# A change to a kernel

A Trainium2 kernel in raw Bass. Each change is traced through the code before it is run; then its result is given, and at the end why.

## The inputs

From the reference program:

~~~python
kernel_name = 'mk_vit_tower_d4_tok_img256_r4_e3ad93'
~~~

The reference program's inputs, by name, type and shape:

~~~text
x: float32 [4, 64, 64, 64]
L0_tok_norm_w: float32 [64]
L0_tok_norm_b: float32 [64]
L0_tok_fc_w: float32 [1, 64]
L0_tok_fc_b: float32 [1]
L0_attn_W_fx: float32 [512, 64]
L0_attn_b_fx: float32 [512]
L0_attn_W_x: float32 [512, 64]
L0_attn_b_x: float32 [512]
L0_attn_W_slice: float32 [64, 64]
L0_attn_b_slice: float32 [64]
L0_attn_temperature: float32 [1, 8, 1, 1]
L0_attn_hy_in_w: float32 [1168, 512]
L0_attn_hy_conv_w: float32 [640, 3]
L0_attn_hy_conv_b: float32 [640]
L0_attn_hy_dt_bias: float32 [8]
L0_attn_hy_A_log: float32 [8]
L0_attn_hy_D: float32 [8]
L0_attn_hy_fcD_w: float32 [8, 512]
L0_attn_hy_norm_w: float32 [512]
L0_attn_hy_out_w: float32 [512, 512]
L0_attn_out_w: float32 [64, 512]
L0_attn_out_b: float32 [64]
L0_ffn_Wr: float32 [64, 8]
L0_ffn_br: float32 [8]
L0_ffn_W1: float32 [8, 64, 128]
L0_ffn_b1: float32 [8, 128]
L0_ffn_W2: float32 [8, 128, 64]
L0_ffn_b2: float32 [8, 64]
L0_ffn_gamma: float32 [64]
L0_ffn_beta: float32 [64]
L1_attn_ln_w: float32 [2, 64]
L1_attn_ln_b: float32 [2, 64]
L1_attn_in_w: float32 [2, 256, 64]
L1_attn_out_w: float32 [2, 64, 128]
L1_attn_conv_w_f: float32 [2, 128, 4]
L1_attn_conv_b_f: float32 [2, 128]
L1_attn_xproj_w_f: float32 [2, 48, 128]
L1_attn_dt_w_f: float32 [2, 128, 16]
L1_attn_dt_b_f: float32 [2, 128]
L1_attn_A_log_f: float32 [2, 128, 16]
L1_attn_Dp_f: float32 [2, 128]
L1_attn_conv_w_r: float32 [2, 128, 4]
L1_attn_conv_b_r: float32 [2, 128]
L1_attn_xproj_w_r: float32 [2, 48, 128]
L1_attn_dt_w_r: float32 [2, 128, 16]
L1_attn_dt_b_r: float32 [2, 128]
L1_attn_A_log_r: float32 [2, 128, 16]
L1_attn_Dp_r: float32 [2, 128]
L1_attn_normf_w: float32 [64]
L1_attn_normf_b: float32 [64]
L1_ffn_attention_mask: float32 [8, 1, 1, 1024]
L1_ffn_wr: float32 [64, 1]
L1_ffn_br: float32 [1]
L1_ffn_w1: float32 [64, 256]
L1_ffn_b1: float32 [256]
L1_ffn_w2: float32 [256, 64]
L1_ffn_b2: float32 [64]
L2_attn_A: float32 [64]
L2_attn_Bv: float32 [64]
L2_attn_C: float32 [64, 48]
L2_attn_M: float32 [48, 8, 1]
L2_attn_M_phi_plus: float32 [24, 64, 64]
L2_attn_M_phi_minus: float32 [24, 64, 64]
L2_ffn_router_w1: float32 [64, 32]
L2_ffn_router_b1: float32 [32]
L2_ffn_router_w2: float32 [32, 6]
L2_ffn_router_b2: float32 [6]
L2_ffn_expert_w1: float32 [6, 64, 64]
L2_ffn_expert_b1: float32 [6, 64]
L2_ffn_expert_w2: float32 [6, 64, 64]
L2_ffn_expert_b2: float32 [6, 64]
L2_ffn_expert_w3: float32 [6, 64, 64]
L2_ffn_expert_b3: float32 [6, 64]
L3_attn_A_diag: float32 [64]
L3_attn_B: float32 [64, 64, 2]
L3_attn_C: float32 [64, 64, 2]
L3_attn_D: float32 [64]
L3_attn_dt: float32 [64]
L3_ffn_Wq_pk: float32 [64, 512]
L3_ffn_pk_keys: float32 [2, 64, 8, 32]
L3_ffn_Wq: float32 [64, 512]
L3_ffn_keys_table: float32 [32768, 64]
L3_ffn_values_table: float32 [32768, 64]
L3_ffn_Wo: float32 [512, 64]
~~~

## The kernel

This version passes the check below. Parts that the changes do not touch are left out, as marked.

~~~python
from contextlib import ExitStack
import numpy as np
import concourse.bass as bass
from concourse import mybir
ALU = mybir.AluOpType
ACT = mybir.ActivationFunctionType
F32 = mybir.dt.float32
I32 = mybir.dt.int32
U32 = mybir.dt.uint32
AX = mybir.AxisListType.X
P = 128
B, D, SEQ = 4, 64, 2048
# ... lines 13 to 15 left out
CH = 512
# ... lines 17 to 19 left out
class Scope:
# ... lines 21 to 26 left out
    def __exit__(self, *e):
        done = self.ctx.__exit__(*e)
        if self.sems and e[0] is None:
# ... lines 30 to 35 left out
    def sb(self, name, shape, dt=F32):
        return self.ctx.enter_context(self.nc.sbuf_tensor(f"{self.name}_{name}", list(shape), dt))
    def ps(self, name, shape, dt=F32):
        return self.ctx.enter_context(self.nc.psum_tensor(f"{self.name}_{name}", list(shape), dt))
    def sem(self, name, pool_dma=False):
        self.sems.append(self.ctx.enter_context(self.nc.semaphore(f"{self.name}_{name}")))
        if pool_dma:
            self.pool_sems.append(self.sems[-1])
        return self.sems[-1]
# ... lines 45 to 48 left out
def norm_turn(nc, name, h, hn, ident, hT=None, ln=None):
    with Scope(nc, name) as s:
# ... lines 51 to 57 left out
        def _(dve):
# ... lines 59 to 70 left out
            for b in range(B):
                t = slice(b * TPB, (b + 1) * TPB)
                dve.wait_ge(rooted, b + 1)
                dve.reciprocal(rstd[:, t], rstd[:, t])
                dve.drain()
                last = dve.tensor_tensor(hn[:, t, :], hn[:, t, :], bc(rstd[:, t], D), ALU.mult)
                if ln is not None:
# ... lines 78 to 83 left out
        def _(act):
# ... lines 85 to 93 left out
            if hT is not None:
                for c in range(NC):
                    act.wait_ge(turns, c + 1)
                    act.activation(hT[0:D, c * CH:(c + 1) * CH], turned[c % 2][:].rearrange("d a p -> d (a p)"),
                                   ACT.Copy).then_inc(copied, 1)
        if hT is not None:
# ... lines 100 to 112 left out
def pack_cols(spec):
    at, n = {}, 0
    for name, rows, cols in spec:
        at[name] = (rows, n, cols)
        n += cols
    return at, n
# ... lines 119 to 121 left out
def select_top(nc, name, score, keep, k, ones, upper, rank=None):
    cols = score.shape[2]
    with Scope(nc, name) as s:
        trial, key, sign, took = (s.sb(n, [P, B], I32) for n in ("trial", "key", "sign", "took"))
        at = s.sb("at", [P, B, cols])
# ... lines 127 to 133 left out
        n_counts, n_ranks = 33, 1 if rank is None else 2
# ... lines 135 to 146 left out
        def _(dve):
            done = [0]
            def count_where(op, values):
                dve.drain()
                dve.tensor_tensor(at[:], score[:], bc(values.bitcast(F32), cols), op)
                dve.drain()
                dve.tensor_reduce(count[:], at[:], AX, ALU.add).then_inc(counted, 1)
# ... lines 154 to 187 left out
            last = dve.tensor_tensor(keep[:], keep[:], at[:], ALU.add)
            if rank is not None:
# ... lines 190 to 227 left out
def image_scores(nc, A, xt, score, ident):
    rows = A["l0_rows"]
    with Scope(nc, "l0i") as s:
# ... lines 231 to 260 left out
        def _(act):
            for k in range(B * G):
                act.wait_ge(turns, k + 1)
                act.activation(xt[:, 8 * k:8 * k + 8, :], turned[k % 2][:], ACT.Copy).then_inc(copied, 1)
# ... lines 265 to 267 left out
        def _(dve):
# ... lines 269 to 291 left out
            dve.reciprocal(var[:], var[:])
# ... lines 293 to 296 left out
HD, GS, HI = 8, 64, 512
NSTATE, HK = 64, 3
CJ = HI // P
# ... lines 300 to 312 left out
def slice_weights(nc, A, h, ident, ones, swT, rawT):
    with Scope(nc, "pw") as s0:
# ... lines 315 to 317 left out
        with Scope(nc, "pf") as s:
# ... lines 319 to 335 left out
            def _(dve):
# ... lines 337 to 339 left out
                dve.reciprocal(temp[:], temp[:])
# ... lines 341 to 346 left out
        with nc.Fori(0, B) as b:
            with Scope(nc, "pb") as u:
# ... lines 349 to 357 left out
                made, lowered, expd, ready = u.sem("made"), u.sem("lowered"), u.sem("expd"), u.sem("ready")
# ... lines 359 to 399 left out
                def _(act):
                    def fetch(c):
# ... lines 402 to 404 left out
                        act.activation(hTt[0:D, c % 2, :], T[:], ACT.Copy).then_inc(fetched, 1)
                    def keep(t):
                        act.wait_ge(flipped, t + 1)
                        act.activation(swT[:, b, :, t * P:(t + 1) * P], X2[t % 2][:], ACT.Copy).then_inc(kept, 1)
                    act.wait_ge(copied, 1)
                    fetch(0)
                    for t in range(TPB):
# ... lines 412 to 414 left out
                        act.activation(sw[:, t % SRING], sw[:, t % SRING], ACT.Exp).then_inc(expd, 1)
# ... lines 416 to 420 left out
                def _(dve):
# ... lines 422 to 429 left out
                    for t in range(TPB):
                        if t + 1 < TPB:
                            lower(t + 1)
                        dve.wait_ge(expd, t + 1)
                        dve.tensor_reduce(tot[:, t % SRING], sw[:, t % SRING], AX, ALU.add)
                        dve.drain()
                        dve.reciprocal(tot[:, t % SRING], tot[:, t % SRING])
# ... lines 437 to 447 left out
def mixer_inputs(nc, A, ident, rawT, xcv, zs, dt_dram, dA_dram):
    with Scope(nc, "qi") as s0:
        uT = s0.sb("uT", [P, CJ, BL])
        with Scope(nc, "qa") as s:
# ... lines 452 to 456 left out
            loaded, made, scaled, turned = (s.sem(n) for n in ("loaded", "made", "scaled", "turned"))
# ... lines 458 to 462 left out
            def _(pe):
                pe.wait_ge(loaded, 16)
                for b in range(B):
                    if b >= 2:
                        pe.wait_ge(scaled, b - 1)
# ... lines 468 to 471 left out
                for b in range(B):
                    pe.wait_ge(scaled, b + 1)
# ... lines 474 to 478 left out
            def _(dve):
                for b in range(B):
# ... lines 481 to 484 left out
                    dve.reciprocal(den[:], den[:])
                    dve.drain()
                    dve.tensor_tensor(us[:, b, :].rearrange("g (h d) -> g h d", h=HD), U[b % 2][:, :, 0:D], bc(den[:], D),
                                      ALU.mult).then_inc(scaled, 1)
# ... lines 489 to 492 left out
        with Scope(nc, "qp") as s:
# ... lines 494 to 518 left out
            def _(pe):
# ... lines 520 to 523 left out
                for g, m in groups:
                    at = HI + (g * P if g <= CJ else HI + NSTATE)
                    for k in range(CJ):
                        last = pe.matmul(X[0:m, g, :], inw[:, k, at:at + m], uT[:, k, :], start=(k == 0),
# ... lines 528 to 535 left out
            def _(act):
                act.wait_ge(loaded, 48)
                act.wait_ge(made, 1)
                act.activation(dt[:], T[:], ACT.Identity, bias=dpar[:, 0:1]).then_inc(mag, 1)
                act.activation(e[:], T[:], ACT.Abs, bias=dpar[:, 0:1]).then_inc(mag, 1)
                act.wait_ge(mag, 2)
                act.activation(e[:], e[:], ACT.Exp, scale=-1.0).then_inc(mag, 1)
                act.wait_ge(mag, 3)
                act.activation(q[:], e[:], ACT.Ln, bias=1.0).then_inc(mag, 1)
# ... lines 545 to 548 left out
                act.activation(dA[:], dt[:], ACT.Exp, scale=dpar[:, 2:3]).then_inc(mag, 1)
                act.wait_ge(zeroed, 1)
                act.wait_ge(made, 2)
                for g, m in groups:
                    act.activation(pad[0:m, g, :, HK - 1:], X[0:m, g, :].rearrange("p (b l) -> p b l", b=B),
                                   ACT.Copy).then_inc(copied, 1)
                act.wait_ge(made, 3)
                act.activation(zs[:], Z[:], ACT.Silu)
                for g, m in groups:
                    act.wait_ge(convd, g + 1)
                    act.activation(xcv[0:m, g], xcv[0:m, g], ACT.Silu, bias=cpar[0:m, g, HK:HK + 1])
            @block.vector
            def _(dve):
# ... lines 562 to 570 left out
                dve.reciprocal(r[:], r[:])
# ... lines 572 to 585 left out
def mixer_scan(nc, A, ident, xcv, zs, dt_dram, dA_dram, ow):
    with Scope(nc, "qs") as s:
# ... lines 588 to 601 left out
        crossed, mixed, mixer, squared = s.sem("crossed"), s.sem("mixed"), s.sem("mixer"), s.sem("squared")
# ... lines 603 to 607 left out
        def _(sp):
# ... lines 609 to 614 left out
            for b in range(B):
                if b >= 2:
                    sp.wait_ge(mixed, b - 1)
                sp.dma_start(dA[:, b % 2], dA_b[b:b + 1].broadcast_to((GS, 2 * HD, GS))).then_inc(decayed[b % 2], 16)
        @block.tensor
        def _(pe):
            pe.wait_ge(params, 80)
            for b in range(B):
# ... lines 623 to 632 left out
                pe.wait_ge(mixed, b + 1)
# ... lines 634 to 656 left out
        def _(act):
            for b in range(B):
# ... lines 659 to 661 left out
                act.activation(ygT[:, :, b * GS:(b + 1) * GS], G1[:], ACT.Copy).then_inc(copied, 1)
        @block.vector
        def _(dve):
            dve.tensor_copy(eye[:], bm(ident[0:GS, 0:GS], HD))
            dve.wait_ge(params, 80)
            for b in range(B):
# ... lines 668 to 693 left out
                dve.tensor_tensor(mt[:, :, 0:GS - 1], mt[:, :, 0:GS - 1], dec[:, 1, :, 1:GS], ALU.add).then_inc(mixed, 1)
# ... lines 695 to 710 left out
                dve.reciprocal(ms[:], ms[:])
# ... lines 712 to 750 left out
def l0_ffn(nc, A, h, ident, ones, upper, dram):
    with Scope(nc, "l0f") as s0:
# ... lines 753 to 762 left out
        with nc.Fori(0, B) as b:
            with Scope(nc, "l0b") as u:
# ... lines 765 to 772 left out
                fetched, mixed, made, active = u.sem("fetched", pool_dma=True), u.sem("mixed"), u.sem("made"), u.sem("active")
# ... lines 774 to 787 left out
                def _(pe):
# ... lines 789 to 802 left out
                    pe.wait_ge(mixed, 1)
# ... lines 804 to 816 left out
                def _(act):
                    def bias(c):
# ... lines 819 to 821 left out
                        act.activation(yT[:, c % 2, :], Y[c % 2][:], ACT.Identity, bias=b2s[:, 0:1]).then_inc(biased, 1)
                    act.wait_ge(fetched, 32 * K0)
                    act.wait_ge(mixed, 1)
                    for k in range(4 * K0):
# ... lines 826 to 828 left out
                        act.activation(hid[:, k % 2, :], X2[k % 2][:], ACT.Gelu,
                                       bias=w2[:, k % K0, D:D + 1]).then_inc(active, 1)
                        if k % K0 == 0 and k >= K0:
                            bias(k // K0 - 1)
                    bias(3)
                @block.vector
                def _(dve):
# ... lines 836 to 843 left out
                    dve.tensor_tensor(w2m[:], w2[:, :, 0:D], bc(mw[:], D), ALU.mult).then_inc(mixed, 1)
# ... lines 845 to 854 left out
def route(nc, A, hT, ones, ident, chosen, rows1, rows2, par):
    with Scope(nc, "l0r") as s:
        wr, br, sel = s.sb("wr", [D, E0]), s.sb("br", [B, E0]), s.sb("sel", [B, B, P])
        mean, p = s.sb("mean", [D, B]), s.sb("p", [B, E0])
        red, scale, pick = s.sb("red", [B, 2]), s.sb("scale", [B, E0]), s.sb("pick", [B, 2 * K0])
# ... lines 860 to 863 left out
        loaded, meaned, made, ready, expd = (s.sem(n) for n in ("loaded", "meaned", "made", "ready", "expd"))
# ... lines 865 to 889 left out
        def _(act):
            for i in range(2):
                act.wait_ge(ready, i + 1)
                act.activation(p[:], p[:], ACT.Exp, accum_out=red[:, 1:2]).then_inc(expd, 1)
            act.wait_ge(ready, 3)
            act.activation(sh[:, 1:2], sh[:, 1:2], ACT.Exp).then_inc(expd, 1)
        @block.vector
        def _(dve):
            def softmax(i):
# ... lines 899 to 902 left out
                dve.wait_ge(expd, i + 1)
                dve.reciprocal(red[:, 1:2], red[:, 1:2])
# ... lines 905 to 914 left out
            dve.tensor_scalar(scale[:], load[:], float(SEQ) / CAPACITY, 1.0, ALU.mult, ALU.max)
            dve.drain()
            dve.reciprocal(scale[:], scale[:])
            dve.drain()
            dve.tensor_tensor(p[:], p[:], scale[:], ALU.mult)
# ... lines 920 to 929 left out
            dve.wait_ge(expd, 3)
            dve.tensor_scalar(red[:, 0:1], sh[:, 1:2], 1.0, None, ALU.add)
            dve.drain()
            dve.reciprocal(pick[:, K0:K0 + 1], red[:, 0:1])
# ... lines 934 to 942 left out
DI, DS, DR, DC, LAYERS = 2 * D, 16, 16, 4, 2
# ... lines 944 to 983 left out
def mamba_layer(nc, A, layer, hh, ident, sel, c_dram):
    PD = DC + 1 + 1 + 1 + DS
    with Scope(nc, f"m{layer}w") as s:
# ... lines 987 to 990 left out
        with Scope(nc, f"m{layer}p") as u:
# ... lines 992 to 1024 left out
            def _(act):
                act.wait_ge(flipped, 1)
                act.activation(inwT[:], turn[:, 0:D], ACT.Copy).then_inc(turned, 1)
# ... lines 1028 to 1041 left out
def mamba_scan(nc, layer, hh, ident, sel, inw, outw, par, negA, xpw, dtw, taps, c_dram):
# ... lines 1043 to 1058 left out
    with Scope(nc, f"m{layer}") as u:
# ... lines 1060 to 1140 left out
        def _(pe):
# ... lines 1142 to 1150 left out
            def convolve(use, r, c, some):
                for i in some:
# ... lines 1153 to 1155 left out
                    at = (2 * pad - i if r else i) + c * CH
                    last = pe.matmul(bank(use), taps[:, r, i, :], hT[:, at:at + CH], start=(i == 0), stop=(i == DC - 1))
# ... lines 1158 to 1225 left out
        def _(act):
# ... lines 1227 to 1231 left out
            def take(use):
                name, q, c = use
                r = q % 2
                if name == "turn":
                    shown(use)
                    act.activation(hT[:, pad + c * CH:pad + (c + 1) * CH], bank(use)[0:D], ACT.Copy).then_inc(x_taken, 1)
                elif name == "conv":
                    shown(use)
                    act.activation(xc[:, r, ch(c)], bank(use), ACT.Identity, bias=par[:, r, DC:DC + 1]).then_inc(x_taken, 1)
                elif name == "list":
# ... lines 1242 to 1245 left out
                    act.activation(listf[:, ch(c)], bank(use), ACT.Copy)
                    act.activation(split[:, r, ch(c)], bank(use), ACT.Copy).then_inc(x_taken, 1)
                elif name == "step":
                    shown(use)
                    act.activation(dt[:, r, ch(c)], bank(use), ACT.Identity, bias=par[:, r, DC + 1:DC + 2])
                    act.activation(dtx[:, r, ch(c)], bank(use), ACT.Abs, bias=par[:, r, DC + 1:DC + 2]).then_inc(x_taken, 1)
                    act.drain()
                    act.activation(dtx[:, r, ch(c)], dtx[:, r, ch(c)], ACT.Exp, scale=-1.0)
                elif name == "one":
# ... lines 1255 to 1259 left out
                    act.activation(bank(use), dtx[:, r, ch(c)], ACT.Identity, bias=1.0).then_inc(x_made, 1)
                elif name == "log":
                    if c == 0:
                        act.wait_ge(x_taken, X_at["one", q, 3] + 1)
                        act.activation(dtx[:, r], dtx[:, r], ACT.Ln, bias=1.0)
                        act.drain()
                    fresh(use)
                    act.activation(bank(use), dtx[:, r, ch(c)], ACT.Copy).then_inc(x_made, 1)
                elif name == "gate":
                    shown(use)
                    act.activation(gate[:, ch(c)], X, ACT.Copy).then_inc(x_taken, 1)
                elif name == "high":
# ... lines 1272 to 1274 left out
                    act.activation(W[:, 1, PE_COLS:], ysum[:, r, PE_COLS:], ACT.Copy).then_inc(x_made, 1)
                else:
                    shown(use)
                    act.activation(hh[:, TPB * q + 8 * c:TPB * q + 8 * c + 8, :],
                                   X.rearrange("p (t d) -> p t d", d=D), ACT.Copy).then_inc(x_taken, 1)
            def round_again(q):
                act.wait_ge(left, q + 1)
                act.activation(split[64:P, q % 2], listf[64:P], ACT.Copy).then_inc(rounded, 1)
# ... lines 1283 to 1285 left out
            def decay(k):
# ... lines 1287 to 1291 left out
                act.activation(dA[:, k % 2], dt[:, q % 2], ACT.Exp,
                               scale=negA[:, q % 2, n:n + 1]).then_inc(decayed, 1)
            def begin(q):
                decay(DS * q)
                if q % 2 == 0:
                    act.activation(ysum[:, q // 2 % 2], xc[:, 0], ACT.Copy,
                                   scale=par[:, 0, DC + 2:DC + 3]).then_inc(direct, 1)
# ... lines 1299 to 1391 left out
def l1_ffn(nc, A, h, ident, ones, upper, dram):
    keep_n = SEQ // 2 - 1
    with Scope(nc, "l1f") as s0:
# ... lines 1395 to 1418 left out
        with nc.Fori(0, B) as b:
            with Scope(nc, "l1b") as u:
# ... lines 1421 to 1453 left out
                def _(act):
                    for k in range(8):
# ... lines 1456 to 1458 left out
                        act.activation(hid[:, k // 2 % 2, k % 2, :], X2[k % 2][:], ACT.Gelu_apprx_tanh,
                                       bias=b1[:, k % 2:k % 2 + 1]).then_inc(active, 1)
# ... lines 1461 to 1471 left out
SK, ST, TAPS = 48, D, 8
# ... lines 1473 to 1477 left out
def l2_attn(nc, A, h, ident, dram):
    with Scope(nc, "l2a") as s0:
# ... lines 1480 to 1483 left out
        with Scope(nc, "l2m") as s:
# ... lines 1485 to 1487 left out
            loaded, scaled, made = s.sem("loaded"), s.sem("scaled"), s.sem("made")
# ... lines 1489 to 1497 left out
            def _(pe):
                pe.wait_ge(scaled, 1)
# ... lines 1500 to 1505 left out
            def _(dve):
# ... lines 1507 to 1514 left out
                dve.tensor_tensor(cb[:, 0, first:first + 1], cb[:, 0, first:first + 1], csum[:, 0:1],
                                  ALU.add).then_inc(scaled, 1)
# ... lines 1517 to 1526 left out
        with nc.Fori(0, B) as b:
            with Scope(nc, "l2r") as u:
# ... lines 1529 to 1558 left out
                def _(act):
                    act.wait_ge(used, HS)
                    for i in range(2):
                        for parity in range(2):
                            last = act.activation(yT[:, i * HALF + parity:(i + 1) * HALF:2],
                                                  Y[parity * D:(parity + 1) * D, i * CH:(i + 1) * CH], ACT.Copy)
                        last.then_inc(woven, 1)
                @block.tensor
                def _(pe):
                    pe.wait_ge(loaded, 64)
                    for q in range(TP):
                        for c in range(2):
                            at = TAPS + 1 - 2 * q + c * SEQ // 2
                            pe.matmul(Y[:, c * CH:(c + 1) * CH], mixer[:, HS + q].rearrange("p a e -> p (a e)"),
                                      late[:, at:at + 2 * CH - 1:2], start=(q == 0), stop=False)
# ... lines 1574 to 1586 left out
def l2_ffn(nc, A, h, ident, dram):
    with Scope(nc, "l2f") as s0:
# ... lines 1589 to 1592 left out
        with nc.Fori(0, B) as b:
            with Scope(nc, "l2b") as u:
# ... lines 1595 to 1612 left out
                ready, expd, iotad = u.sem("ready"), u.sem("expd"), u.sem("iotad")
# ... lines 1614 to 1659 left out
                def _(act):
                    act.activation(hT_c[:], hT_b[:, b], ACT.Copy).then_inc(fetched, 1)
                    act.wait_ge(loaded, 16 * 8)
                    for c in range(4):
                        act.wait_ge(routed, c + 1)
                        act.activation(rh[:, c * CH:(c + 1) * CH], R[:], ACT.Relu, bias=rb1[:, 0:1]).then_inc(relued, 1)
                    act.wait_ge(ready, 1)
                    act.activation(prob[:, :, 0:E2], prob[:, :, 0:E2], ACT.Exp).then_inc(expd, 1)
                    act.wait_ge(diffed, 1)
                    act.activation(sh[:, :, 1], sh[:, :, 1], ACT.Exp).then_inc(weighed, 1)
                    for n in range(24):
# ... lines 1671 to 1674 left out
                        act.activation(a1[:, q, :] if layer == 0 else a2[:, c % 2, q, :], X2[n % 2][:], ACT.Relu,
                                       bias=b12[:, layer, q:q + 1]).then_inc(active, 1)
                @block.vector
                def _(dve):
# ... lines 1679 to 1690 left out
                    dve.wait_ge(expd, 1)
                    dve.tensor_reduce(red[:], p6, AX, ALU.add)
                    dve.drain()
                    dve.reciprocal(red[:], red[:])
# ... lines 1695 to 1708 left out
                    dve.reciprocal(sh[:, :, 0], red[:])
# ... lines 1710 to 1733 left out
def l3_attn(nc, A, h, ident, dram):
    with Scope(nc, "l3x") as s0:
        hn, hT = s0.sb("hn", [P, NT, D]), s0.sb("hT", [D, TOK])
        norm_turn(nc, "l3xn", h, hn, ident, hT)
        with Scope(nc, "l3y") as s:
# ... lines 1739 to 1773 left out
            def _(act):
# ... lines 1775 to 1777 left out
                for c in range(NC):
                    act.wait_ge(made, c + 1)
                    act.activation(u[:, c * CH:(c + 1) * CH], X[c % 2][:], ACT.Copy, scale=DTS).then_inc(driven, 1)
            @block.vector
            def _(dve):
# ... lines 1783 to 1798 left out
                dve.reciprocal(IS, IS)
# ... lines 1800 to 1856 left out
                dve.drain()
                dve.tensor_copy(y2[:, :, 1:BLK], ends[:, v, 1, :, 0:BLK - 1])
                dve.tensor_tensor(z2[:, :, 1:BLK], z2[:, :, 1:BLK], ends[:, v, 0, :, 0:BLK - 1], ALU.add)
                steps(True).then_inc(ran, 1)
                dve.tensor_tensor(prod[:], hn[:], bm(drow[:], NT), ALU.mult)
                dve.drain()
                dve.tensor_tensor(h[:], h[:], prod[:], ALU.add)
                dve.drain()
                for c in range(NT // 8):
                    dve.wait_ge(out, c + 1)
                    dve.tensor_tensor(h[:, 8 * c:8 * c + 8, :], h[:, 8 * c:8 * c + 8, :], Y[:, c % 4],
                                      ALU.add).then_inc(taken, 1)
HEADS, KEYS, TOPK, KV = 8, 64, 16, 2 * D
G2 = 2 * HEADS
GATHERED = (5, 5, 5, 5)
G_HEADS = [(b, n) for b in range(B) for n in range(GATHERED[b])]
D_HEADS = [(b, n) for b in range(B) for n in range(GATHERED[b], HEADS)]
PERIOD, BEFORE = 20, (0, 2, 4, 5, 8, 9, 10, 12, 14, 16, 18, 19)
LAG, UNITS_FROM, PIECES_FROM = 7, 16, 13
QUAD = 4
DQ, GQ = QUAD * len(D_HEADS), QUAD * len(G_HEADS)
QUADS = DQ + GQ
STEPS = QUAD * (QUADS + LAG) + 1
TILES = KEYS * KEYS // P
COPIES = TOPK * GQ // QUADS
GOT, RING, FREED = 4, 5, 1
ABSENT = float(TOPK)
HIGH, NARROW = 4, 4
WIDE_CELLS = HIGH * TOPK
CELLS = WIDE_CELLS + (TOPK - HIGH) * NARROW
APART = 256.0
def l3_ffn(nc, A, h, ident, ones, dram):
    with Scope(nc, "l3f") as s0:
        hT = s0.sb("hT", [P, TOK // 2])
        with Scope(nc, "l3g") as s:
            hn, hT0 = s.sb("hn", [P, NT, D]), s.sb("hT0", [D, TOK])
            norm_turn(nc, "l3n", h, hn, ident, hT0)
            with Scope(nc, "l3d") as u:
                moved = u.sem("moved")
                block = u.ctx.enter_context(nc.Block())
                @block.sync
                def _(sp):
                    for i in range(2):
                        sp.dma_start(hT[i * D:(i + 1) * D], hT0[:, i * TOK // 2:(i + 1) * TOK // 2]).then_inc(moved, 16)
                    sp.wait_ge(moved, 32)
        with Scope(nc, "l3k") as s:
            wsim, iota = s.sb("wsim", [P, G2 * KEYS]), s.sb("iota", [P, TOPK, TOPK], BF16)
            wq, wo = s.sb("wq", [P, HEADS, 2 * D]), s.sb("wo", [P, HEADS, D])
            mask, lanes = s.sb("mask", [P, P]), s.sb("lanes", [P, KEYS, TOPK], I16)
            sel, counts = s.sb("sel", [P, TILES, P], BF16), s.sb("counts", [P, 2, TOPK], BF16)
            push, least = s.sb("push", [P, P], BF16), s.sb("least", [P, 1])
# ... lines 1908 to 1963 left out
def first_piece(s):
    return TILES * DQ * (s - PIECES_FROM) // (QUAD * QUADS)
def pick_order():
    def due(kind, i):
        if kind == "g":
            return UNITS_FROM + QUAD * TOPK * i / COPIES - 10
        return PIECES_FROM + QUAD * QUADS * i / DQ - 9
# ... lines 1971 to 1979 left out
def mix_heads(nc, table, h, hT, ident, ones, wsim, iota, wq, wo, mask, lanes, sel, counts, push, least):
    wsim_h = wsim[:].rearrange("d (p h k) -> d h p k", p=2, h=HEADS)
    picks, attends = pick_order(), attend_order()
    kinds = [attends[n // QUAD] for n in range(QUAD * QUADS)]
    depth = [QUAD * (kinds[n][1] % QUAD) + n % QUAD for n in range(QUAD * QUADS)]
    chunk0 = [0]
    for i in depth:
        chunk0.append(chunk0[-1] + i // 4 + 1)
    def quad_of(kind, g):
        return gather_quad(g) if kind == "g" else dense_quad(g)
    def tile_at(s):
        n = s - QUAD * LAG
        return n if 0 <= n < QUAD * QUADS else None
    def pick_at(s):
        return (s // QUAD, s % QUAD) if 0 <= s < QUAD * QUADS else (None, None)
# ... lines 1995 to 2005 left out
    def made_at(s):
        n = tile_at(s + 2)
        return kinds[n] if n is not None and n % QUAD == 0 else None
    def wide(s):
        return any(n is not None and depth[n] >= 3 * QUAD for n in (tile_at(s), tile_at(s + 1)))
# ... lines 2011 to 2018 left out
    def extras(s):
# ... lines 2020 to 2023 left out
        if dense_picked(s, 5) is not None:
# ... lines 2025 to 2028 left out
        if dense_picked(s, 7) is not None:
            uses.append(("inverse", dense_picked(s, 7)))
        return uses
    def chunks(s):
        return depth[tile_at(s)] // 4 + 1 if tile_at(s) is not None else 0
    def turns(s):
        return max(chunks(s), len(pieces(s)), len(extras(s)))
    T_uses = [("sim", 0)]
    for s in range(STEPS):
        for c in range(turns(s)):
            if c < chunks(s):
                T_uses.append(("flip", tile_at(s), c))
            T_uses += extras(s)[c:c + 1]
    T_at = {use: n for n, use in enumerate(T_uses)}
    with Scope(nc, "l3m") as u:
        sim, rest = u.sb("sim", [P, 2, QUAD, 2, KEYS]), u.sb("rest", [P, 2, KEYS])
        best, where = u.sb("best", [P, QUAD, 2, TOPK]), u.sb("where", [P, QUAD, 2, TOPK], U32)
        whereb, partb = u.sb("whereb", [P, 2, QUAD, TOPK], BF16), u.sb("partb", [P, 2, QUAD, TOPK], BF16)
        pair, pair2 = u.sb("pair", [P, CELLS]), u.sb("pair2", [P, CELLS])
        hot, code = u.sb("hot", [P, 2 * KEYS * TOPK], BF16), u.sb("code", [P, 2, TOPK], I16)
        final, pos = u.sb("final", [P, 2, QUAD, TOPK]), u.sb("pos", [P, QUAD, TOPK], U32)
        part, side = u.sb("part", [P, 2, QUAD, TOPK], U32), u.sb("side", [P, 2, QUAD, TOPK])
        rowf, row = u.sb("rowf", [P, QUAD, TOPK]), u.sb("row", [P, RING, QUAD, TOPK], U32)
        low, total, inv = u.sb("low", [P, 2, QUAD]), u.sb("total", [P, 2, QUAD]), u.sb("inv", [P, QUAD])
        weight, unused = u.sb("weight", [P, RING, QUAD, TOPK]), u.sb("unused", [P, QUAD, TOPK])
        got, spread = u.sb("got", [P, GOT, TOPK, KV]), u.sb("spread", [P, 2, KV, TOPK])
        kv = u.sb("kv", [P, 3, QUAD, KV])
        kvT = {k: u.sb(f"kvT_{k}", [KV, SEQ]) for k in "gd"}
# ... lines 2057 to 2063 stand in the diff
        mid, tail = u.sb("mid", [P, 2, CH], BF16), u.sb("tail", [P, 2, CH], BF16)
        diag, invT = u.sb("diag", [P, QUAD, P]), u.sb("invT", [P, 2, CH])
        V, W, stage = u.sb("V", [P, CH], BF16), u.sb("W", [P, CH]), u.sb("stage", [KV, CH])
        S, T = u.ps("S", [P, SEQ]), u.ps("T", [P, CH])
        O, DX, acc = u.ps("O", [P, CH]), u.ps("DX", [P, CH]), u.ps("acc", [P, CH])
        picked, found, weighed = u.sem("picked"), u.sem("found"), u.sem("weighed")
        shared, parted, summed = u.sem("shared"), u.sem("parted"), u.sem("summed")
        t_made, t_taken = u.sem("t_made"), u.sem("t_taken")
        scored, peaked, expd, mixed, scaled = (u.sem(n) for n in ("scored", "peaked", "expd", "mixed", "scaled"))
        ranked, highd, leftd = u.sem("ranked"), u.sem("highd"), u.sem("leftd")
        midd, taild, diagd, inverted = u.sem("midd"), u.sem("taild"), u.sem("diagd"), u.sem("inverted")
        levelled, lifted, crossed = u.sem("levelled"), u.sem("lifted"), u.sem("crossed")
        grown, blended = u.sem("grown"), u.sem("blended")
        staged, placed = u.sem("staged"), u.sem("placed")
        tabled = [u.sem(f"tabled{i}") for i in range(4)]
        gathered = [[u.sem(f"gathered{b}{v}", pool_dma=True) for v in range(GOT)] for b in range(B)]
        block = u.ctx.enter_context(nc.Block())
        UNITS = QUAD * GQ
        PER_B = UNITS // B
        def arrived(unit):
            return gathered[unit // PER_B][unit % GOT], 16 * TOPK * (unit % PER_B // GOT + 1)
        def copies_done(unit, rows):
            return (unit * TOPK + rows) // FREED
        def key_rows(kind, c):
            return D if c in ((1, 3) if kind == "g" else (1, 2)) else 0
        def table_load(d):
            return 3 * (d // QUAD) + (0, 1, 1, 2)[d % QUAD]
        def cols(kind, g):
            b, n, c = quad_of(kind, g)
            lo = b % 2 * SEQ + c * CH
            return b // 2 * D, n, c, lo
        @block.sync
        def _(sp):
            for d in range(DQ):
# ... lines 2098 to 2109 left out
        def _(pool):
            for unit in range(UNITS):
                if unit % QUAD == 0:
                    pool.wait_ge(found, unit // QUAD + 1)
                for j in range(TOPK):
                    if unit >= GOT and j % FREED == 0:
                        pool.wait_ge(parted, copies_done(unit - GOT, j + FREED))
                    pool.indirect_dma_start(got[:, unit % GOT, j, :], None, table,
                                            bass.IndirectOffsetOnAxis(
                                                ap=row[:, unit // QUAD % RING, unit % QUAD, j:j + 1], axis=0)
                                            ).then_inc(arrived(unit)[0], 16)
            for unit in range(UNITS - GOT, UNITS):
                pool.wait_ge(*arrived(unit))
        @block.tensor
        def _(pe):
# ... lines 2125 to 2146 left out
            def make_vo(kind, g):
# ... lines 2148 to 2152 left out
                for t in range(QUAD):
                    at = c * CH + t * P
                    last = pe.matmul(T[:, t * D:(t + 1) * D], kvT[kind][v:v + D, at:at + P], wo[v:v + D, n, :],
                                     start=True, stop=True)
                last.then_inc(t_made, 1)
            def scores(n, behind):
                kind, g = kinds[n]
                i, slot = depth[n], n // QUAD % 2
                t = n % QUAD
                if n:
                    pe.wait_ge(expd, n)
                if i >= 3 * QUAD and behind:
                    pe.wait_ge(grown, behind)
                pe.wait_ge(t_taken, T_at["vo", kind, g] + 1)
                for c in range(i // 4 + 1):
                    hi, k = min((i + 1) * P, (c + 1) * CH), key_rows(kind, c)
                    last = pe.matmul(S[:, c * CH:hi], qT[k:k + D, slot, t * P:(t + 1) * P],
                                     kvT[kind][k:k + D, c * CH:hi], start=True, stop=True)
                last.then_inc(scored, 1)
            def flip(n, c):
                fresh_T("flip", n, c)
                for a in range(4 * c, min(4 * c + 4, depth[n] + 1)):
                    last = pe.transpose(T[:, (a % 4) * P:(a % 4 + 1) * P], prob[:, a * P:(a + 1) * P], ident[:])
                last.then_inc(t_made, 1)
# ... lines 2177 to 2184 stand in the diff
                                     start=(a == 0), stop=(a == depth[n]))
                last.then_inc(mixed, 1)
            def bank(k):
                return S[:, 3 * CH:] if k in second else DX[:]
            def level(k):
                if k % TILES == 0:
                    pe.wait_ge(taild, k // TILES + 1)
                if k:
                    pe.wait_ge(grown, k - 1 if other(k) else k)
                pe.matmul(bank(k), sel[:, k % TILES, :], ranksT[:, k // TILES % 2, :],
                          start=True, stop=True).then_inc(levelled, 1)
            def cross(k):
                pe.wait_ge(lifted, k + 1)
                for i, x in enumerate((high, mid, tail)):
                    pe.matmul(bank(k), sel[:, k % TILES, :], x[:, k // TILES % 2, :], start=(i == 0), stop=False)
                pe.matmul(bank(k), push[:], V[:], start=False, stop=True).then_inc(crossed, 1)
            def blend(k):
                tile = k % TILES
                if tile % 8 == 0:
                    pe.wait_ge(tabled[tile // 8], 32 * (table_load(k // TILES) + 1))
                if tile == 0 and k:
                    pe.wait_ge(staged, k // TILES)
                pe.wait_ge(grown, k + 1)
                pe.matmul(acc[:], values[:, tile, :], W[:], start=(tile == 0),
# ... lines 2209 to 2240 left out
            for s in range(STEPS):
                n, nxt = tile_at(s), tile_at(s + 1)
# ... lines 2243 to 2247 left out
                if nxt is not None:
                    scores(nxt, max((k + 1 for k in second if k < first_piece(s)), default=0))
                if n is not None:
                    pe.wait_ge(expd, n + 1)
# ... lines 2252 to 2268 left out
        def _(act):
            def next_T(*use):
                act.wait_ge(t_made, T_at[use] + 1)
            def take_similar(p):
# ... lines 2273 to 2275 left out
                act.activation(sim[:, p % 2], T[:].rearrange("p (t s k) -> p t s k", t=QUAD, s=2),
                               ACT.Copy).then_inc(t_taken, 1)
            def weigh(p):
                kind, g = picks[p]
                act.wait_ge(picked, p + 1)
                for t in range(QUAD):
                    out = weight[:, g % RING, t, :] if kind == "g" else unused[:, t, :]
                    last = act.activation(out, final[:, p % 2, t, :], ACT.Exp, bias=low[:, p % 2, t:t + 1],
                                          accum_out=total[:, p % 2, t:t + 1])
                last.then_inc(weighed, 1)
            def part_up(some):
                for k in some:
# ... lines 2288 to 2291 left out
                        if unit >= 2:
                            act.wait_ge(summed, unit - 1)
                        act.wait_ge(*arrived(unit))
                    copy = act.activation(spread[:, unit % 2, :, j], got[:, unit % GOT, j, :], ACT.Copy,
                                          scale=weight[:, g % RING, t, j:j + 1])
                    if j % FREED == FREED - 1:
                        copy.then_inc(parted, 1)
            def take_q(kind, g, slot):
                c = g % QUAD
                next_T("q", kind, g)
                act.activation(qT[:, slot, :], T[:], ACT.Copy, scale=float(D) ** -0.5).then_inc(t_taken, 1)
                if kind == "d":
                    act.wait_ge(staged, g + 1)
                    act.activation(kvT["d"][:, c * CH:(c + 1) * CH], stage[:], ACT.Copy).then_inc(placed, 1)
            def take_kv(kind, g):
                c = g % QUAD
                next_T("kv", kind, g)
                act.activation(kvT["g"][:, c * CH:(c + 1) * CH], T[:], ACT.Copy).then_inc(t_taken, 1)
            def take_vo(kind, g):
                c = g % QUAD
                next_T("vo", kind, g)
                act.activation(vo[kind][:, 4 * c:4 * c + 4, :], T[:, 0:QUAD * D].rearrange("p (t d) -> p t d", d=D),
# ... lines 2314 to 2324 stand in the diff
                if k >= 2:
                    act.wait_ge(mixed, k - 1)
                to = (min(4 * c + 4, depth[n] + 1) - 4 * c) * P
                act.activation(probT[:, k % 2, 0:to], T[:, 0:to], ACT.Copy).then_inc(t_taken, 1)
            def lift(k):
                act.wait_ge(levelled, k + 1)
                act.activation(V[:], S[:, 3 * CH:] if k in second else DX[:], ACT.Relu, bias=least[:], scale=1.0).then_inc(lifted, 1)
            def grow(k):
                act.wait_ge(crossed, k + 1)
                act.activation(W[:], S[:, 3 * CH:] if k in second else DX[:], ACT.Exp).then_inc(grown, 1)
            def take_ranks(d):
                next_T("ranks", d)
                act.activation(ranksT[:, d % 2, :], T[:], ACT.Copy).then_inc(t_taken, 1)
            def take_centred(d):
                next_T("centred", d)
                if d:
                    act.wait_ge(taild, d)
                act.activation(shown[:], T[:], ACT.Copy).then_inc(t_taken, 1)
                act.drain()
                act.activation(high[:, d % 2, :], shown[:], ACT.Copy).then_inc(highd, 1)
            def round_left(d):
                act.wait_ge(leftd, d + 1)
                act.activation(mid[:, d % 2, :], shown[:], ACT.Copy).then_inc(midd, 1)
                act.wait_ge(inverted, d + 1)
                for t in range(QUAD):
                    last = act.activation(diag[:, t, :], ident[:], ACT.Copy, scale=inv[:, t:t + 1])
                last.then_inc(diagd, 1)
            def take_inverse(d):
                next_T("inverse", d)
                if d >= 2:
                    act.wait_ge(staged, d - 1)
                act.activation(invT[:, d % 2, :], T[:], ACT.Copy).then_inc(t_taken, 1)
            def take_extra(use, slot):
                if use[0] == "sim":
                    take_similar(use[1])
                elif use[0] == "q":
                    take_q(*use[1:], slot)
                elif use[0] == "kv":
                    take_kv(*use[1:])
                elif use[0] == "vo":
                    take_vo(*use[1:])
                elif use[0] == "ranks":
                    take_ranks(use[1])
                elif use[0] == "centred":
                    take_centred(use[1])
                else:
                    take_inverse(use[1])
            take_similar(0)
            for s in range(STEPS):
                n, todo = tile_at(s), pieces(s)
                mine = list(copies(s))
                share = -(-max(len(mine) - 1, 0) // (3 * turns(s))) if turns(s) else len(mine)
                def some_up(mine=mine, share=share):
                    part_up(mine[:share])
                    del mine[:share]
                coming = tile_at(s + 1)
                if todo:
                    lift(todo[0])
                part_up(mine[:1])
                del mine[:1]
                if coming is not None and turns(s) == 0:
                    attend(coming)
                for c in range(turns(s)):
                    if c < chunks(s):
                        take_flip(n, c)
                    some_up()
                    if c < len(todo):
                        grow(todo[c])
                    some_up()
                    ahead = c + 1 < len(todo) and other(todo[c + 1])
                    if ahead:
                        lift(todo[c + 1])
                    if coming is not None and c == turns(s) - 1:
                        attend(coming)
                    for use in extras(s)[c:c + 1]:
                        take_extra(use, (s + 2 - QUAD * LAG) // QUAD % 2)
                    some_up()
                    if c + 1 < len(todo) and not ahead:
                        lift(todo[c + 1])
                part_up(mine)
                p, t = pick_at(s - 1)
                if t == QUAD - 1:
                    weigh(p)
                if dense_picked(s, 6) is not None:
# ... lines 2409 to 2414 left out
        def _(dve):
# ... lines 2416 to 2451 left out
            def rank(t, half):
# ... lines 2453 to 2456 left out
                if half == 0:
# ... lines 2458 to 2460 left out
                    with nc.allow_low_precision(reason="counts of at most 16 are whole in bfloat16"):
# ... lines 2462 to 2475 left out
            def decode(g, slot, half):
# ... lines 2477 to 2510 left out
                dve.tensor_scalar(row[:, g % RING], rowf[:], float(n * KEYS * KEYS), None, ALU.add).then_inc(found, 1)
# ... lines 2512 to 2518 left out
            def share(p):
                kind, g = picks[p]
                dve.wait_ge(weighed, p + 1)
                if kind == "d":
                    if g:
                        dve.wait_ge(diagd, g)
                    dve.reciprocal(inv[:], total[:, p % 2, :]).then_inc(inverted, 1)
                    return
                dve.reciprocal(total[:, p % 2, :], total[:, p % 2, :])
                dve.drain()
                dve.tensor_tensor(weight[:, g % RING], weight[:, g % RING], bc(total[:, p % 2, :], TOPK),
                                  ALU.mult).then_inc(shared, 1)
            def sum_up(unit):
                g, t = unit // QUAD, unit % QUAD
                if t == 0 and g >= 3:
                    dve.wait_ge(t_made, T_at["kv", "g", g - 3] + 1)
                dve.wait_ge(parted, copies_done(unit, TOPK))
                out = kv[:, g % 3, t, :].rearrange("p (s d) -> p s d", s=2)
                dve.tensor_reduce(out[:, ::-1, :] if g % 2 else out, spread[:, unit % 2].rearrange(
                    "p (s d) j -> p s d j", s=2), AX, ALU.add).then_inc(summed, 1)
            def peak(n):
                dve.wait_ge(scored, n + 1)
                i = depth[n]
                at = S[:, i * P:(i + 1) * P]
                dve.tensor_tensor(at, at, mask[:], ALU.add)
                dve.drain()
                if n >= 2:
                    dve.wait_ge(expd, n - 1)
                dve.tensor_reduce(nmax[:, n % 2:n % 2 + 1], S[:, 0:(i + 1) * P], AX, ALU.max,
                                  negate=True).then_inc(peaked, 1)
# ... lines 2549 to 2555 stand in the diff
                                         h[:, at, :], ALU.mult, ALU.add).then_inc(scaled, 1)
            def store(g):
                dve.wait_ge(blended, TILES * (g + 1))
                if g:
                    dve.wait_ge(placed, g)
                dve.wait_ge(t_taken, T_at["inverse", g] + 1)
                dve.tensor_tensor(stage[:], acc[:], invT[:, g % 2, :], ALU.mult).then_inc(staged, 1)
            for s in range(STEPS):
                n = tile_at(s)
                todo = pieces(s)
                done = [(i, k // TILES - 1) for i, k in enumerate(todo) if k and k % TILES == 0]
                if not todo and pieces(s - 1):
                    done = [(0, DQ - 1)]
                when, held = done[0] if done else (None, None)
                if n is not None:
# ... lines 2571 to 2577 stand in the diff
                kind, g = picks[p] if p is not None else (None, None)
                if kind:
                    dve.drain()
                    if t == 0:
                        dve.wait_ge(t_taken, T_at["sim", p] + 1)
                    top(t, p % 2)
                if when == 1:
                    store(held)
                if kind:
                    top_pairs(kind, t, p % 2)
                d = dense_picked(s, 6)
                if d is not None:
                    dve.wait_ge(highd, d + 1)
                    dve.tensor_tensor(shown[:], shown[:], high[:, d % 2, :], ALU.subtract).then_inc(leftd, 1)
                d = dense_picked(s, 7)
                if d is not None:
                    dve.wait_ge(midd, d + 1)
                    dve.tensor_tensor(tail[:, d % 2, :], shown[:], mid[:, d % 2, :], ALU.subtract).then_inc(taild, 1)
                past, end = pick_at(s - 2)
                if end == QUAD - 1:
                    share(past)
                if kind == "d":
                    if t == 0 and g:
                        dve.wait_ge(t_made, T_at["ranks", g - 1] + 1)
                    rank(t, 0)
                elif kind and t == QUAD - 1:
                    dve.drain()
                    decode(g, p % 2, 0)
                if when is not None and when >= 2:
                    store(held)
                unit = unit_summed(s)
                if unit is not None:
                    sum_up(unit)
                if kind == "d":
                    rank(t, 1)
                    if t == QUAD - 1:
                        dve.drain()
# ... lines 2615 to 2620 stand in the diff
        block = s.ctx.enter_context(nc.Block())
        @block.gpsimd
        def _(pool):
            pool.memset(ones[:], 1.0)
            pool.drain()
            pool.memset(ident[:], 0.0).then_inc(filled, 1)
            pool.wait_ge(filled, 1)
            pool.memset(upper[:], 1.0).then_inc(filled, 1)
            pool.wait_ge(filled, 2)
            pool.affine_select(out=ident[:], in_=ident[:], compare_op=ALU.not_equal, fill=1.0, base=0,
                               pattern=[[-1, P]], channel_multiplier=1)
            pool.affine_select(out=upper[:], in_=upper[:], compare_op=ALU.is_ge, fill=0.0, base=0,
                               pattern=[[1, P]], channel_multiplier=-1)
def store_stream(nc, h, out):
    with Scope(nc, "store") as s:
        stored = s.sem("stored")
        block = s.ctx.enter_context(nc.Block())
        @block.sync
        def _(sp):
            sp.dma_start(out.rearrange("(t p) d -> p t d", p=P), h[:]).then_inc(stored, 16)
            sp.wait_ge(stored, 16)
def tower(nc, A, out):
# ... lines 2643 to 2740 left out
~~~

## The check

Each version is built for the chip and then run in the instruction-level simulator with its race detector on. The run must end, and the outputs must be finite and agree with the reference within bounds. A version can fail by a data race, a semaphore race, a deadlock, NaN or inf, wrong values, a read of memory that it has not written, or a refusal by the build. The simulator fills memory that was never written with NaN and refuses most reads of bytes that still belong to an earlier tile.

## Change 1, to the kernel above

~~~diff
--- before.py
+++ after.py
@@ -2057,7 +2057,7 @@
         vo = {k: u.sb(f"vo_{k}", [P, TPB, D]) for k in "gd"}
         qT = u.sb("qT", [P, 2, CH])
         prob, probT = u.sb("prob", [P, SEQ]), u.sb("probT", [P, 2, CH])
-        nmax, psum, pinv = u.sb("nmax", [P, 2]), u.sb("psum", [P, 2]), u.sb("pinv", [P, 2])
+        nmax, psum, pinv = u.sb("nmax", [P, 2]), u.sb("psum", [P, 3]), u.sb("pinv", [P, 2])
         values, centred = u.sb("values", [P, TILES, KV]), u.sb("centred", [P, QUAD, 2, KEYS])
         ranks, shown = u.sb("ranks", [P, QUAD, 2, KEYS]), u.sb("shown", [P, CH])
         ranksT, high = u.sb("ranksT", [P, 2, CH], BF16), u.sb("high", [P, 2, CH], BF16)
@@ -2177,8 +2177,8 @@
             def mixing(n, c):
                 kind, g = kinds[n]
                 pe.wait_ge(t_taken, T_at["flip", n, c] + 1)
-                if n >= 1 and c == 0:
-                    pe.wait_ge(scaled, n)
+                if n >= 2 and c == 0:
+                    pe.wait_ge(scaled, n - 1)
                 for a in range(4 * c, min(4 * c + 4, depth[n] + 1)):
                     last = pe.matmul(O[:, n % 2 * D:(n % 2 + 1) * D],
                                      probT[:, (chunk0[n] + c) % 2, (a % 4) * P:(a % 4 + 1) * P], vo[kind][:, a, :],
@@ -2314,11 +2314,11 @@
                                ACT.Copy).then_inc(t_taken, 1)
             def attend(n):
                 act.wait_ge(peaked, n + 1)
-                if n >= 2:
-                    act.wait_ge(scaled, n - 1)
+                if n >= 3:
+                    act.wait_ge(scaled, n - 2)
                 to = (depth[n] + 1) * P
                 act.activation(prob[:, 0:to], S[:, 0:to], ACT.Exp,
-                               bias=nmax[:, n % 2:n % 2 + 1], accum_out=psum[:, n % 2:n % 2 + 1]).then_inc(expd, 1)
+                               bias=nmax[:, n % 2:n % 2 + 1], accum_out=psum[:, n % 3:n % 3 + 1]).then_inc(expd, 1)
             def take_flip(n, c):
                 k = chunk0[n] + c
                 next_T("flip", n, c)
@@ -2549,7 +2549,7 @@
             def scale(n):
                 at = quad_of(*kinds[n])[0] * TPB + depth[n]
                 dve.wait_ge(expd, n + 1)
-                dve.reciprocal(pinv[:, n % 2:n % 2 + 1], psum[:, n % 2:n % 2 + 1])
+                dve.reciprocal(pinv[:, n % 2:n % 2 + 1], psum[:, n % 3:n % 3 + 1])
                 dve.drain()
                 dve.wait_ge(mixed, chunk0[n + 1])
                 dve.scalar_tensor_tensor(h[:, at, :], O[:, n % 2 * D:(n % 2 + 1) * D], pinv[:, n % 2:n % 2 + 1],
@@ -2571,7 +2571,7 @@
                     peak(n)
                 if when == 0:
                     store(held)
-                before = tile_at(s - 1)
+                before = tile_at(s - 2)
                 if before is not None:
                     scale(before)
                 p, t = pick_at(s)
@@ -2615,6 +2615,7 @@
                         centre(g, p % 2)
                 elif kind and t == QUAD - 1:
                     decode(g, p % 2, 1)
+            scale(QUAD * QUADS - 1)
 def constants(nc, ident, ones, upper):
     with Scope(nc, "const") as s:
         filled = s.sem("filled")
~~~

### Trace

1. The hunks in order.
 - `psum` grows from `[P, 2]` to `[P, 3]` F32 in SBUF, 4 bytes more per partition.
 - `mixing(n, c)` on PE replaces `scaled >= n` (from n = 1) by `scaled >= n - 1` (from n = 2), ahead of writing PSUM `O`, columns `n % 2 * D`.
 - `attend(n)` on ACT replaces `scaled >= n - 1` by `scaled >= n - 2`, and its `accum_out` goes to `psum[:, n % 3]`.
 - `scale(n)` on DVE reads `psum[:, n % 3]`.
 - The DVE loop scales `tile_at(s - 2)` in place of `tile_at(s - 1)`.
 - `scale(QUAD * QUADS - 1)` is added after the loop.

2. Trip counts. `GATHERED` gives 20 gathered and 12 dense heads, so GQ = 80, DQ = 48, QUADS = 128, and there are 512 tiles. STEPS = 4 * 135 + 1 = 541, and tile n sits at s = n + 28. At s = 28 and 29, `tile_at(s - 2)` is None; at s = 30 it is tile 0. At s = 540 it is tile 510. The added line stands at the indentation of `for s in range(STEPS)`, so it runs once, for tile 511. All 512 tiles are scaled once, in order, and `chunk0[512]` exists because `chunk0` has 513 entries. The count of `scaled` therefore still means "tiles 0 to value - 1 are done".

3. Does the three-slot `psum` keep each sum until it is read? `attend(3)` writes slot 0, last used by tile 0. It waits for `scaled >= 1`, which follows `scale(0)` and its reciprocal. `attend(511)` writes slot 1 after `scaled >= 509`, so tile 508 has been read. Writer and reader both use `n % 3`, and `scale` waits for `expd >= n + 1` before reading. The slots are sound.

4. `pinv` and `nmax` still have two slots. `pinv[n % 2]` is written and read only by DVE inside `scale`; the reciprocal is followed by `dve.drain()` before its use. `scale(n + 2)` overwrites the slot with the whole of `scale(n + 1)`, and its drain, in between. At the tail, `scale(510)` and `scale(511)` use different slots. `peak(n)` still waits for `expd >= n - 1` before overwriting `nmax[n % 2]`. Nothing here changed its guard.

5. Can the looser waits form a cycle? `mixing(2, 0)` wants `scaled >= 1`, from `scale(0)`, which DVE issues at s = 30 after `peak(2)`. That peak needs `scored >= 3`, from `scores(2)`, which PE issues at s = 29 as `nxt`, a step before `mixing(2, 0)`. `scale(0)` needs `mixed >= chunk0[1]`, from `mixing(0)`, earlier still. `attend(n)` wants `scale(n - 3)`, issued in the step of tile n - 1. `scale(511)` waits for `mixed >= chunk0[512]`, which comes from PE work needing only `scaled >= 510`, reached by `scale(509)` at s = 539. No cycle appears in the printed waits.

6. Now `O`. Is the data of a slot safe? `mixing(n)` writes columns `n % 2 * 64` onward, and `scaled >= n - 1` says tile n - 2, the previous owner, has been read. The `start=(a == 0)` matmul clears written-bits over the whole bank, but group n - 1 was finished by the same PE queue earlier, so no partial sum is lost. The values in both column ranges are intact by address.

7. Is it also safe by bank? `O` is `u.ps("O", [P, CH])`, 512 F32, which is 2 KiB per partition: one bank. Slot 0 is bytes 0 to 255 and slot 1 is bytes 256 to 511, both on all 128 partitions. The Trainium skill's page on PSUM says a TensorE write and a VectorE read of one bank and quadrant at the same time raise a collision, disjoint columns included, and that the guard must be by bank. So `mixing(n)` must be ordered against the read of `O` in `scale(n - 1)`.

8. Before the change, `mixing(n, 0)` waited for `scaled >= n`, so `scale(n - 1)` had finished with the bank. Now take n = 100. `mixing(100, 0)` waits for `scaled >= 99`, meaning tiles 0 to 98. `scale(99)` reads `O[:, 64:128]` while the matmuls of tile 100 write `O[:, 0:64]`.

9. Does another chain order the pair? `scale(99)` runs on DVE at s = 129, after `peak(101)`, which waits for `scored >= 102`. PE issues `scores(101)` at s = 128 in `if nxt is not None`, ahead of the printed `pe.wait_ge(expd, n + 1)` for tile 100. So DVE may be released before tile 100 is mixed. `scale(99)` itself waits for `mixed >= chunk0[100]`, the end of tile 99 only, not of tile 100. In the other direction, the flips of tile 100 need `expd >= 101`; `attend(100)` needs `peaked >= 101` and `scaled >= 98`, neither of which includes `scale(99)`. `take_flip` waits for `t_made` and an earlier `mixed`. Neither direction is closed.

10. Do other waits close it incidentally? The DVE waits between, such as `t_taken` for "sim", `highd`, `midd`, `weighed` and `parted`, depend on the step's kind and position and name no tile-100 mixing. `store` waits for `blended`, and no `store` falls at s = 128 or 129. PE lines 2252 to 2268, which place the calls of `mixing` in a step, are left out; the printed `mixing` shows its own guard. At the tail, `scale(510)` against `mixing(511)` has the same shape: `scaled >= 510` covers tile 509 at most.

11. SBUF growth of 4 bytes is negligible, and the new operands are SBUF slices of an existing kind. `h[:, at, :]` is written one step later by the same engine, and the last write still precedes the end of the block.

12. Weighing: slots, counts and tail hold, and no deadlock or stale sum was found. The one fault is that PE writes bank `O` for tile n while DVE may read the same bank for tile n - 1, with no semaphore between them, on nearly every tile. The forecast is a race report of the PSUM bank-conflict kind, ahead of any wrong value.

Verdict before the run: it fails with a data race (chance of passing: 9 in 100).

### Result

The version failed with a data race.

~~~text
PsumBankConflict: PSUM bank conflict (core 0): DVE READ(l3m_O) and the earlier PE WRITE(l3m_O) both use PSUM bank 5, partitions 0-31, and nothing orders them: the earlier instruction is PE instruction #5612 and engine DVE is only synchronized with PE instructions through #5603.
Prior Instruction I-40861 :  PE Matmult out=[dt.float32@l3m_O_set+64:[[512, 128], [1, 64]]] in=[dt.float32@l3m_vo_d_set+64:[[1024, 128], [1, 64]], dt.float32@l3m_probT_set+640:[[1024, 128], [1, 128]]] start_tensor_calc=False stop_tensor_calc=True tile_size=(128, 128) tile_position=(0, 0)  update:S[l3m_mixed]++1
Current Instruction I-93425 : DVE TensorScalarPtr wait:S[l3m_mixed]>=1 out=[dt.float32@tower_h_set:[[4096, 128], [1, 64]]] in=[dt.float32@l3m_O_set:[[512, 128], [1, 64]], dt.float32@l3m_pinv_set:[[2, 128], [1, 1]], dt.float32@tower_h_set:[[4096, 128], [1, 64]]] op0=AluOpType.mult reverse0=False op1=AluOpType.add reverse1=False apply_transpose=False is_tensor_scalar_addr=False is_scalar_tensor_tensor=True is_tensor_tensor_scan=False negate_second_output=False  update:S[l3m_scaled]++1
~~~

## Why change 1 failed

Another version passed the same check. Against the failing version (the hunks that bear on the fault; 2 others are left out):

~~~diff
--- before.py
+++ after.py
@@ -2057,7 +2057,8 @@
         vo = {k: u.sb(f"vo_{k}", [P, TPB, D]) for k in "gd"}
         qT = u.sb("qT", [P, 2, CH])
         prob, probT = u.sb("prob", [P, SEQ]), u.sb("probT", [P, 2, CH])
-        nmax, psum, pinv = u.sb("nmax", [P, 2]), u.sb("psum", [P, 3]), u.sb("pinv", [P, 2])
+        nmax, psum, pinv = u.sb("nmax", [P, 2]), u.sb("psum", [P, LATER]), u.sb("pinv", [P, 2])
+        told = u.sb("told", [P, LATER, D])
         values, centred = u.sb("values", [P, TILES, KV]), u.sb("centred", [P, QUAD, 2, KEYS])
         ranks, shown = u.sb("ranks", [P, QUAD, 2, KEYS]), u.sb("shown", [P, CH])
         ranksT, high = u.sb("ranksT", [P, 2, CH], BF16), u.sb("high", [P, 2, CH], BF16)
@@ -2070,6 +2071,7 @@
         shared, parted, summed = u.sem("shared"), u.sem("parted"), u.sem("summed")
         t_made, t_taken = u.sem("t_made"), u.sem("t_taken")
         scored, peaked, expd, mixed, scaled = (u.sem(n) for n in ("scored", "peaked", "expd", "mixed", "scaled"))
+        o_taken = u.sem("o_taken")
         ranked, highd, leftd = u.sem("ranked"), u.sem("highd"), u.sem("leftd")
         midd, taild, diagd, inverted = u.sem("midd"), u.sem("taild"), u.sem("diagd"), u.sem("inverted")
         levelled, lifted, crossed = u.sem("levelled"), u.sem("lifted"), u.sem("crossed")
@@ -2177,10 +2179,10 @@
             def mixing(n, c):
                 kind, g = kinds[n]
                 pe.wait_ge(t_taken, T_at["flip", n, c] + 1)
-                if n >= 2 and c == 0:
-                    pe.wait_ge(scaled, n - 1)
+                if n >= 1 and c == 0:
+                    pe.wait_ge(o_taken, n)
                 for a in range(4 * c, min(4 * c + 4, depth[n] + 1)):
-                    last = pe.matmul(O[:, n % 2 * D:(n % 2 + 1) * D],
+                    last = pe.matmul(O[:, 0:D],
                                      probT[:, (chunk0[n] + c) % 2, (a % 4) * P:(a % 4 + 1) * P], vo[kind][:, a, :],
                                      start=(a == 0), stop=(a == depth[n]))
                 last.then_inc(mixed, 1)
@@ -2326,6 +2328,9 @@
                     act.wait_ge(mixed, k - 1)
                 to = (min(4 * c + 4, depth[n] + 1) - 4 * c) * P
                 act.activation(probT[:, k % 2, 0:to], T[:, 0:to], ACT.Copy).then_inc(t_taken, 1)
+            def take_O(n):
+                act.wait_ge(mixed, chunk0[n + 1])
+                act.activation(told[:, n % LATER, :], O[:, 0:D], ACT.Copy).then_inc(o_taken, 1)
             def lift(k):
                 act.wait_ge(levelled, k + 1)
                 act.activation(V[:], S[:, 3 * CH:] if k in second else DX[:], ACT.Relu, bias=least[:], scale=1.0).then_inc(lifted, 1)
@@ -2380,6 +2385,8 @@
                 coming = tile_at(s + 1)
                 if todo:
                     lift(todo[0])
+                if tile_at(s - 1) is not None:
+                    take_O(tile_at(s - 1))
                 part_up(mine[:1])
                 del mine[:1]
                 if coming is not None and turns(s) == 0:
@@ -2549,10 +2556,10 @@
             def scale(n):
                 at = quad_of(*kinds[n])[0] * TPB + depth[n]
                 dve.wait_ge(expd, n + 1)
-                dve.reciprocal(pinv[:, n % 2:n % 2 + 1], psum[:, n % 3:n % 3 + 1])
-                dve.drain()
-                dve.wait_ge(mixed, chunk0[n + 1])
-                dve.scalar_tensor_tensor(h[:, at, :], O[:, n % 2 * D:(n % 2 + 1) * D], pinv[:, n % 2:n % 2 + 1],
+                dve.reciprocal(pinv[:, n % 2:n % 2 + 1], psum[:, n % LATER:n % LATER + 1])
+                dve.drain()
+                dve.wait_ge(o_taken, n + 1)
+                dve.scalar_tensor_tensor(h[:, at, :], told[:, n % LATER, :], pinv[:, n % 2:n % 2 + 1],
                                          h[:, at, :], ALU.mult, ALU.add).then_inc(scaled, 1)
             def store(g):
                 dve.wait_ge(blended, TILES * (g + 1))
~~~

The pair is `scale(0)` on DVE against `mixing(1, 0)` on PE. The DVE instruction I-93425 waits for `l3m_mixed>=1`, which is `chunk0[1]`, and reads `l3m_O_set` at offset 0. The PE instruction I-40861 writes `l3m_O_set+64`, the odd slot, with `probT` offset 640 = 512 + 128, so slot 1 and a = 1, the last matmul of tile 1.

Both slots lie in the one 2 KiB bank of `O`. The change made the guard `if n >= 2 and c == 0: pe.wait_ge(scaled, n - 1)`, so `mixing(1, 0)` has no wait on `scaled` at all. Meanwhile `before = tile_at(s - 2)` puts `scale(0)` a step later. `mixed >= 1` orders it only after tile 0, and DVE's knowledge ends at PE #5603, before #5612. In the starting kernel `scaled >= n` protected the bank.

The repair cures it. `take_O` copies `O[:, 0:D]` into `told` after `mixed` reaches `chunk0[n + 1]`, and raises `o_taken`. `mixing` waits for `o_taken >= n`, and `scale` reads `told` in SBUF, so DVE leaves the bank.

The deciding rule is the PSUM page's: TensorE and VectorE must be kept apart by bank and quadrant, disjoint columns included. By that page an overlap on a chip raises an error and corrupts reads; this version was not run there.

The trace in hindsight. Steps 7 to 9 decided it: one bank for both slots, `scaled >= n - 1` covering tiles only through n - 2, and `scale(n - 1)` waiting for nothing from tile n. The trace worked tile 100 with 99; the message names the first such pair, tiles 1 and 0, where the guard is absent altogether.

Step 10 noted that the lines placing the calls of `mixing` are left out. The message settles that, for this pair, no hidden wait orders the two accesses. "on nearly every tile" in step 12 remains not run, since the report stops at the first pair. The absence of a deadlock in step 5 was not tested through to the end either.

To carry over. When a wait on a PSUM tile with column slots is relaxed by one iteration, check whether the slots share a 2 KiB bank. If they do, the TensorE write must be ordered against the other engine's read of the neighbouring slot too.
